# A change to a kernel

A Trainium2 kernel in raw Bass. Each change is traced through the code before it is run; then its result is given, and at the end why.

## The inputs

From the reference program:

~~~python
kernel_name = 'mk_seq_postln_d1_jaxref_r8_02c4b4'
_drawn_inputs = setup_inputs
def setup_inputs(seed: int=0):
    np.random.seed(seed)
    _w = jnp.asarray
    def _L0_attn_setup():
        import jax, jax.numpy as jnp
        import numpy as np
        DIM = 128
        HEADS = 16
        DIM_HEAD = DIM // HEADS
        LATENT = DIM // 4
        SCALE = DIM_HEAD ** (-0.5)
        key = jax.random.key(seed)
        ks = jax.random.split(key, 8)
        B, S = (2, 256)
        init = lambda k, shape, fan_in: jax.random.normal(k, shape, jnp.float32) * fan_in ** (-0.5)
        return {'x': jax.random.normal(ks[0], (B, S, DIM), jnp.float32), 'Wq': init(ks[1], (DIM, DIM), DIM), 'bq': jnp.zeros((DIM,), jnp.float32), 'Wl': init(ks[2], (DIM, LATENT), DIM), 'bl': jnp.zeros((LATENT,), jnp.float32), 'Wk': init(ks[3], (LATENT, DIM), LATENT), 'bk': jnp.zeros((DIM,), jnp.float32), 'Wv': init(ks[4], (LATENT, DIM), LATENT), 'bv': jnp.zeros((DIM,), jnp.float32), 'Wo': init(ks[5], (DIM, DIM), DIM), 'bo': jnp.zeros((DIM,), jnp.float32)}
    _L0_attn_in = _L0_attn_setup()
    def _L0_ffn_setup():
        import jax, jax.numpy as jnp
        import numpy as np
        B, L, H, E, FF, C = (4, 256, 128, 8, 512, 2)
        key = jax.random.key(seed)
        ks = jax.random.split(key, 6)
        s = 0.02
        return {'x': jax.random.normal(ks[0], (B, L, H), dtype=jnp.float32), 'Wg': jax.random.normal(ks[1], (H, E), dtype=jnp.float32) * s, 'W1': jax.random.normal(ks[2], (E, H, FF), dtype=jnp.float32) * s, 'b1': jnp.zeros((E, FF), dtype=jnp.float32), 'W2': jax.random.normal(ks[3], (E, FF, H), dtype=jnp.float32) * s, 'b2': jnp.zeros((E, H), dtype=jnp.float32)}
    _L0_ffn_in = _L0_ffn_setup()
    _d = {'L0_attn_x': _L0_attn_in['x'], 'L0_attn_Wq': _L0_attn_in['Wq'], 'L0_attn_bq': _L0_attn_in['bq'], 'L0_attn_Wl': _L0_attn_in['Wl'], 'L0_attn_bl': _L0_attn_in['bl'], 'L0_attn_Wk': _L0_attn_in['Wk'], 'L0_attn_bk': _L0_attn_in['bk'], 'L0_attn_Wv': _L0_attn_in['Wv'], 'L0_attn_bv': _L0_attn_in['bv'], 'L0_attn_Wo': _L0_attn_in['Wo'], 'L0_attn_bo': _L0_attn_in['bo'], 'L0_ffn_Wg': _L0_ffn_in['Wg'], 'L0_ffn_W1': _L0_ffn_in['W1'], 'L0_ffn_b1': _L0_ffn_in['b1'], 'L0_ffn_W2': _L0_ffn_in['W2'], 'L0_ffn_b2': _L0_ffn_in['b2']}
    _x0 = _d['L0_attn_x']
    _d['L0_attn_x'] = jax.random.normal(jax.random.fold_in(jax.random.key(seed), 1), (16, 256, 128), dtype=_x0.dtype)
    del _x0
    return _d
def setup_inputs(seed=0):
    import zlib
    import numpy as np
    out = dict(_drawn_inputs(seed))
    spreads = {'L0_attn_bq': (0.0, 0.436),
     'L0_attn_bl': (0.0, 0.1),
     'L0_attn_bk': (0.0, 0.8),
     'L0_attn_bv': (0.0, 0.1),
     'L0_attn_bo': (0.0, 0.1),
     'L0_ffn_b1': (0.0, 0.427),
     'L0_ffn_b2': (0.0, 0.1)}
    factors = {}
    for name, (base, spread) in spreads.items():
        noise = np.random.default_rng([zlib.crc32(name.encode()), seed]).standard_normal(out[name].shape)
        drawn = base * np.exp(spread * noise) if base else spread * noise
        out[name] = jnp.asarray(drawn.astype(out[name].dtype))
    for name, factor in factors.items():
        out[name] = (out[name] * factor).astype(out[name].dtype)
    return out
~~~

## The kernel

This version passes the check below. Parts that the changes do not touch are left out, as marked.

~~~python
from contextlib import ExitStack
import concourse.bass as bass
from concourse import mybir
P = 128
ALU = mybir.AluOpType
ACT = mybir.ActivationFunctionType
AX = mybir.AxisListType.X
F32 = mybir.dt.float32
F32R = mybir.dt.float32r
BF16 = mybir.dt.bfloat16
F16 = mybir.dt.float16
I32 = mybir.dt.int32
U32 = mybir.dt.uint32
BATCHES, SEQ, D = 16, 256, 128
HEADS, DH, LATENT = 16, 8, 32
EXPERTS, FF = 8, 512
TOKENS = BATCHES * SEQ
CAPACITY = TOKENS * 2 // EXPERTS
TILES = TOKENS // P
PAIRS = BATCHES // 2
NPART = TILES * EXPERTS
SCALE = DH ** -0.5
EPS = 1e-5
NR = NG = 4
TERMS = 3
GATED = D + EXPERTS
CHUNKS = CAPACITY // P
SEARCH_STEPS = 12
FBLK = FF // P
GROUPS = [(0, 2), (2, 6)]
HOT_TILES = [16, 4]
HOT_PARTS = [TILES // tiles for tiles in HOT_TILES]
EARLY_TURN = (1, 6)
BLOCKS = [[(0, 2)], [(2, 4), (6, 2)]]
TURN_CHUNK = 3
ID_BASE = TOKENS // 2
ALL_HEADS = BATCHES * HEADS
LEAD = 14
AFTER_PV = LEAD + HEADS + 2
PREP_AT = {"xT": -9, "latent": -7, "k": -4, "q": 0, "v": 25}
MAX_AT = 5
TAIL_AT = {"norm": 3, "oT": 6, "y": 10, "xcT": 14, "logits": 18}
STATS_AT, RAW_AT, WG_AT = 12, 2, 10
SLOTS, LOAD_X_AT = 3, 4
N_PERMS = 4 * 2
PREP_STEPS = 2 * HEADS
def schedule():
    at = {}
    for p in range(1, PAIRS):
        for job, step in PREP_AT.items():
            at.setdefault(PREP_STEPS * (p - 1) + (step if p > 1 else max(step, 0)), []).append((job, p))
    for m in range(BATCHES * NG):
        at.setdefault(NR * m + MAX_AT, []).append(("max", m))
    for b in range(BATCHES):
        for job, step in TAIL_AT.items():
            at.setdefault(HEADS * b + AFTER_PV + step, []).append((job, b))
    return at
JOBS_AT = schedule()
PROLOGUE = [(job, 0) for job in PREP_AT]
NUMBER = {job: n for n, job in enumerate(PROLOGUE + [job for step in sorted(JOBS_AT) for job in JOBS_AT[step]])}
STEPS = max(JOBS_AT) + 1
class Count:
    def __init__(self):
        self.value = 0
    def next(self):
        self.value += 1
        return self.value
def head_of(r, gg):
    return 2 * NG * (r // 2) + 2 * gg + r % 2
def post_ln_layer(nc, x, Wq, bq, Wl, bl, Wk, bk, Wv, bv, Wo, bo, Wg, W1, b1, W2, b2, out):
    with ExitStack() as ctx:
        def sb(name, shape, dt=F32):
            return ctx.enter_context(nc.sbuf_tensor(name, shape, dt))
        def psum(name, shape):
            return ctx.enter_context(nc.psum_tensor(name, shape, F32))
        def sem(name):
            return ctx.enter_context(nc.semaphore(name))
        q_split = nc.dram_tensor("q_split", [2, NR, 1 + TERMS, DH, NG, 2, SEQ], F32, kind="Internal").ap()
        k_split = nc.dram_tensor("k_split", [2, NR, 1 + TERMS, DH, NG, 2, SEQ], F32, kind="Internal").ap()
        x1_table = nc.dram_tensor("x1_table", [TOKENS, GATED], F32, kind="Internal").ap()
        summed = nc.dram_tensor("summed", [TOKENS, D], F32, kind="Internal").ap()
        banks = psum("banks", [P, 8, 512])
        ps_first, ps_job = banks[:, 0:3], banks[:, 3:5]
        ps_second = banks[:, 5:7]
        ps_pv = banks[:, 7].rearrange("p (r i) -> p r i", r=2)
        ps_up, ps_turn = banks[:, 0:4], banks[:, 4]
        ps_a = ps_job[:, 0]
        ident = sb("ident", [P, P])
        ones = sb("ones", [P, P])
        eps_col, warm = sb("eps_col", [P, 1]), sb("warm", [P, 1])
        wq_nat, wq = sb("wq_nat", [P, P]), sb("wq", [P, P])
        wk_nat, wk = sb("wk_nat", [LATENT, P]), sb("wk", [LATENT, P])
        wl, wv = sb("wl", [P, LATENT]), sb("wv", [LATENT + 1, P])
        wo, wg = sb("wo", [P, P]), sb("wg", [P, EXPERTS])
        bias_rows = sb("bias_rows", [1, 2, P])
        bo_all = sb("bo_all", [P, P])
        bias_perm = sb("bias_perm", [1, 2, P])
        bl_col = sb("bl_col", [LATENT, 1])
        bq_col, bk_col = sb("bq_col", [P, 1]), sb("bk_col", [P, 1])
        b1_rows, b1_cols = sb("b1_rows", [EXPERTS * FBLK, P]), sb("b1_cols", [P, EXPERTS * FBLK])
        b2_all = sb("b2_all", [P, EXPERTS, D])
        wgc = sb("wgc", [P, EXPERTS])
        rows = sb("rows", [P, TILES, GATED])
        xT = sb("xT", [P, 2 * SEQ])
        latT = sb("latT", [LATENT + 1, 2 * SEQ])
        kq_full = sb("kq_full", [P, 2, 2 * SEQ])
        k_full, q_full = kq_full[:, 0], kq_full[:, 1]
        k_hi, k_lo = sb("k_hi", [P, 2 * SEQ], F32R), sb("k_lo", [P, 2 * SEQ], F32R)
        q_hi, q_lo = sb("q_hi", [P, 2 * SEQ], F32R), sb("q_lo", [P, 2 * SEQ], F32R)
        v_stage = sb("v_stage", [P, 4, D])
        v_ones = sb("v_ones", [P, 2, 2, HEADS, 32])
        q_stack = sb("q_stack", [P, SLOTS, NR, NG, SEQ], F32R)
        k_stack = sb("k_stack", [P, 2, NG, 2, SEQ], F32R)
        row_max = sb("row_max", [P, NG, 2 * NR])
# ... lines 115 to 118 left out
        o_nat, oT = sb("o_nat", [P, 2, D]), sb("oT", [P, SEQ])
# ... lines 120 to 122 left out
        xcT = sb("xcT", [P, SEQ])
# ... lines 124 to 126 left out
        late_in, experts_in = sem("late_in"), sem("experts_in")
        weights_in, consts_set, perm_done = sem("weights_in"), sem("consts_set"), sem("perm_done")
        bias_made, bias_out, warmed = sem("bias_made"), sem("bias_out"), sem("warmed")
        k_half_in = [sem(f"k_half_in{b}") for b in range(2)]
        zeros_set, blocks_out, padding_set = sem("zeros_set"), [sem(f"blocks_out{i}") for i in range(2)], sem("padding_set")
        x_in = [sem(f"x_in{p}") for p in range(PAIRS)]
        job_full, job_free = [sem(f"job_full{i}") for i in range(2)], [sem(f"job_free{i}") for i in range(2)]
        b1_out = sem("b1_out")
        rows_biased, latent_one = sem("rows_biased"), sem("latent_one")
        hi_done, k_hi_done, q_hi_done = sem("hi_done"), sem("k_hi_done"), sem("q_hi_done")
        k_cut, q_cut = sem("k_cut"), sem("q_cut")
        k_stored, q_stored = sem("k_stored"), sem("q_stored")
        q_in, k_in = [sem(f"q_in{i}") for i in range(SLOTS)], [sem(f"k_in{i}") for i in range(2)]
        shift_in = [sem(f"shift_in{i}") for i in range(NG)]
        first_full, first_free = sem("first_full"), sem("first_free")
        second_full, exp_done = sem("second_full"), sem("exp_done")
        v_ready, pv_done, o_copied = sem("v_ready"), sem("pv_done"), sem("o_copied")
        den_done, stats_done = sem("den_done"), sem("stats_done")
        indices_set, linked_step = sem("indices_set"), sem("linked_step")
# ... lines 146 to 172 left out
        def by_group(flat):
            return [flat[:, TILES * 32 * first:TILES * 32 * (first + n)].rearrange("p (t e s) -> p t e s", t=TILES, e=n)
                    for first, n in GROUPS]
# ... lines 176 to 206 left out
        SCATTERED = 16 * CHUNKS
        block = ctx.enter_context(nc.Block())
        def product_of(first, n):
            at = {0: ps_second[:, 0, 0:64], 2: ps_second[:, 1, 0:128], 6: ps_second[:, 0, 64:128]}[first]
            return at[0:32 * n]
        def bank_of(job):
            return ps_job[:, NUMBER[job] % 2]
        def last_free(engine, job):
            if NUMBER[job] >= 2:
                engine.wait_ge(job_free[NUMBER[job] % 2], NUMBER[job] // 2)
        def made(engine, job):
            engine.wait_ge(job_full[NUMBER[job] % 2], NUMBER[job] // 2 + 1)
        def copied_out(engine, job):
            engine.wait_ge(job_free[NUMBER[job] % 2], NUMBER[job] // 2 + 1)
        x_tiled = x.rearrange("b (s p) d -> p (b s) d", p=P)
        summed_rows = summed.rearrange("(p t) d -> p t d", p=P)
        out_rows = out.rearrange("b s d -> (b s) d").rearrange("(p t) d -> p t d", p=P)
        N_WEIGHTS, N_LATE, N_EXPERTS, N_BLOCKS = 8, 3, 2, 3
        BY_DVE = 2
        QT = TILES // 4
        @block.sync
        def _(sp):
            sp.dma_start(rows[:, 0:4, 0:D], x_tiled[:, 0:4]).then_inc(x_in[0], 16)
            for dst, src in ((wl[:], Wl), (bl_col[:], bl.unsqueeze(1)), (wk_nat[:], Wk),
                             (wv[LATENT:LATENT + 1], bv.unsqueeze(0))):
                sp.dma_start(dst, src).then_inc(weights_in, 16)
            def write_blocks(ring):
                block_of = lambda split, first, last: split[ring, :, 0, first:last].rearrange("r d g s i -> r (d g s i)")
                sp.dma_start(block_of(q_split, 0, DH), probs[0:NR * 2 * DH, 0:2]).then_inc(blocks_out[ring], 16)
                sp.dma_start(block_of(k_split, 1, DH), probs[0:NR * 2 * (DH - 1), 0:2]).then_inc(blocks_out[ring], 16)
                sp.dma_start(block_of(k_split, 0, 1), probs[0:NR * 2, 2:4]).then_inc(blocks_out[ring], 16)
            sp.wait_ge(zeros_set, 2)
            write_blocks(0)
            sp.dma_start(rows[:, 4:8, 0:D], x_tiled[:, 4:8]).then_inc(x_in[1], 16)
            late_loads = [(bo_all[:], bo.unsqueeze(0).to_broadcast([P, D])), (wo[:], Wo), (wg[:], Wg)]
            assert len(late_loads) == N_LATE
            for dst, src in late_loads:
                sp.dma_start(dst, src).then_inc(late_in, 16)
            def load_shift(m):
                b, r = divmod(m, NR)
                copied_out(sp, ("max", m))
                sp.dma_start(q_stack[32 * r:32 * r + 1, b % SLOTS, r].rearrange("p g i -> p (g i)").bitcast(F32),
                             shift_t[:, r].bitcast(F32)).then_inc(shift_in[r], 16)
            def load_w1(e, side):
                sp.dma_start(w1_buf[:, side], W1[e]).then_inc(w1_in[side], 16)
            def load_w2(e, side):
                sp.dma_start(w2_buf[:, side], W2[e].rearrange("(c f) h -> f c h", f=P)).then_inc(w2_in[side], 16)
            write_blocks(1)
            expert_loads = [(b2_all[:], b2.rearrange("e h -> (e h)").unsqueeze(0).to_broadcast([P, EXPERTS * D])),
                            (b1_rows[:], b1.rearrange("e (c f) -> (e c) f", f=P))]
            for m in range(BATCHES * NG):
                load_shift(m)
            for dst, src in expert_loads:
                sp.dma_start(dst, src).then_inc(experts_in, 16)
            for side in range(2):
                load_w1(side, side)
                load_w2(side, side)
            sp.wait_ge(rows_scaled, TILES)
            sp.dma_start(summed.rearrange("(t p) d -> p t d", p=P), rows[:, :, 0:D]).then_inc(sum_out, 16)
            sp.wait_ge(gates_made, 1)
            sp.dma_start(x1_table.rearrange("(t p) d -> p t d", p=P), rows[:]).then_inc(table_out, 16)
            for e in range(2, EXPERTS):
                sp.wait_ge(up_full, 8 * (e - 1))
                load_w1(e, e % 2)
                sp.wait_ge(down_full, 2 * (e - 1))
                load_w2(e, e % 2)
            for e in range(EXPERTS):
                sp.wait_ge(scattered[e], SCATTERED)
            for q in range(4):
                sp.dma_start(xc_all[:, q * QT:(q + 1) * QT], summed_rows[:, q * QT:(q + 1) * QT]).then_inc(f_in[q], 16)
            for q in range(4):
                sp.wait_ge(f_done, (QT - BY_DVE) * (q + 1))
                sp.wait_ge(f_done_too, BY_DVE * (q + 1))
                sp.dma_start(out_rows[:, q * QT:(q + 1) * QT], xc_all[:, q * QT:(q + 1) * QT]).then_inc(f_out, 16)
            sp.wait_ge(f_out, 64)
        @block.gpsimd
        def _(pool):
# ... lines 284 to 322 left out
            def load_k(p):
                if p >= 2:
                    pool.wait_ge(second_full, 2 * HEADS * (p - 1))
                if p == 1:
                    pool.wait_ge(blocks_out[1], 16 * N_BLOCKS)
                pool.wait_ge(k_stored, 16 * TERMS * (p + 1))
                g.dma_start(k_stack[:, p % 2].rearrange("p g s i -> p (g s i)").bitcast(F32),
                            k_split[p % 2].rearrange("r t d g s i -> (r t d) (g s i)")).then_inc(k_in[p % 2], 16)
            def load_q(b):
                if b == 2:
                    pool.wait_ge(padding_set, SLOTS)
                if b >= SLOTS:
                    pool.wait_ge(second_full, HEADS * (b - SLOTS + 1))
                pool.wait_ge(q_stored, 16 * TERMS * (b // 2 + 1))
                for r in range(NR):
                    g.dma_start(q_stack[32 * r:32 * r + 32, b % SLOTS, r].bitcast(F32),
                                q_split[b // 2 % 2, r, :, :, :, b % 2].rearrange("t d g i -> (t d) g i")
                                ).then_inc(q_in[b % SLOTS], 16)
            def copy_v(b):
                side = b % 2
                if b >= 2:
                    pool.wait_ge(pv_done, NG * (b - 1))
                src = v_stage[:, 2 * side:2 * side + 2].rearrange("p j (h d) -> p j h d", h=HEADS)
                for i in range(2):
                    at = i * (DH + 1)
                    g.tensor_copy(v_ones[:, side, :, i::2, at:at + DH], src[:, :, i::2]).then_inc(v_ready, 1)
            def add_bias(p):
                these = rows[:, 4 * p:4 * p + 4, 0:D]
                g.tensor_tensor(these, these, bo_all[:].unsqueeze(1).to_broadcast([P, 4, D]),
                                ALU.add).then_inc(rows_biased, 1)
            g.iota(part_i[:], pattern=[[0, 2]], base=0, channel_multiplier=1).then_inc(indices_set, 1)
            g.iota(col_i[:, 0], pattern=[[0, 16], [1, EXPERTS]], base=0, channel_multiplier=0).then_inc(indices_set, 1)
# ... lines 355 to 362 left out
            pool.wait_ge(blocks_out[0], 16 * N_BLOCKS)
            for b in range(2):
                pool.wait_ge(k_stored, 16 * TERMS)
                g.dma_start(k_stack[:, 0, :, b].bitcast(F32),
                            k_split[0, :, :, :, :, b].rearrange("r t d g i -> (r t d) g i")).then_inc(k_half_in[b], 16)
                pool.wait_ge(padding_set, b + 1)
                load_q(b)
            copied_out(pool, ("v", 0))
            copy_v(0)
            pool.wait_ge(late_in, 16 * N_LATE)
            made(pool, ("xT", 0))
            add_bias(0)
            for p in range(1, PAIRS):
                made(pool, ("xT", p))
                add_bias(p)
                split(p)
                if p > 1:
                    copied_out(pool, ("v", p - 1))
                    copy_v(2 * p - 2)
# ... lines 382 to 388 left out
            for part in range(HOT_PARTS[0]):
                ts = slice(part * HOT_TILES[0], (part + 1) * HOT_TILES[0])
                pool.wait_ge(hot_b_made, part + 1)
                ids = token_id[:, ts].unsqueeze(2).unsqueeze(3).to_broadcast([P, HOT_TILES[0], GROUPS[0][1], 32])
                g.tensor_tensor(hot_b[0][:, ts], hot_b[0][:, ts], ids, ALU.mult).then_inc(hot_id_made[0], 1)
            every, halves = range(CHUNKS), (range(CHUNKS // 2), range(CHUNKS // 2, CHUNKS))
            def gather(e, chunks=every):
                side = e % 2
                if e >= 2:
                    pool.wait_ge(turned, 2 * (e - 1))
                    pool.wait_ge(gates_kept, e - 1)
                for c in chunks:
                    g.indirect_dma_start(taken[:, side, c], None, x1_table,
                                         bass.IndirectOffsetOnAxis(ap=index[:, e, c:c + 1], axis=0)
                                         ).then_inc(taken_in[2 * side + c // 4], 16)
            def scatter(e, chunks=every):
                if e:
                    pool.wait_ge(scattered[e - 1], SCATTERED)
                for c in chunks:
                    pool.wait_ge(y_made, CHUNKS * e + c + 1)
                    g.indirect_dma_start(summed, bass.IndirectOffsetOnAxis(ap=index[:, e, c:c + 1], axis=0),
                                         y_out[:, e % 2, c], None, compute_op=ALU.add).then_inc(scattered[e], 16)
            pool.wait_ge(found, 1)
            pool.wait_ge(table_out, 16)
# ... lines 413 to 424 left out
            scatter(EXPERTS - 2)
            scatter(EXPERTS - 1)
        @block.scalar
        def _(act):
            s = nc.scalar
            for dst, src in ((wq_nat[:], Wq), (bias_rows[:, 0], bq.unsqueeze(0)), (bias_rows[:, 1], bk.unsqueeze(0)),
                             (wv[0:LATENT], Wv)):
                act.dma_start(dst, src).then_inc(weights_in, 16)
            def evacuate(job, n):
                if job not in ("xT", "latent", "k", "q", "v", "oT", "xcT"):
                    return
                made(act, (job, n))
                bank = bank_of((job, n))
                if job == "xT":
                    ins = s.copy(xT[:], bank)
                elif job == "latent":
                    ins = s.activation(latT[0:LATENT], bank[0:LATENT], ACT.Identity, bias=bl_col[:, 0:1])
                elif job in ("k", "q"):
                    full, col, cut_sem = (k_full, bk_col, k_cut) if job == "k" else (q_full, bq_col, q_cut)
                    if n:
                        act.wait_ge(cut_sem, n)
                    ins = s.activation(full, bank, ACT.Identity, bias=col[:, 0:1])
                elif job == "v":
                    if n:
                        act.wait_ge(v_ready, 4 * n)
                    ins = s.copy(v_stage[:].rearrange("p a b -> p (a b)"), bank)
                elif job == "oT":
                    ins = s.copy(oT[:], bank[:, 0:SEQ])
                else:
                    ins = s.copy(xcT[:], bank[:, 0:SEQ])
                ins.then_inc(job_free[NUMBER[(job, n)] % 2], 1)
            act.wait_ge(consts_set, 3)
            s.activation(warm[:], eps_col[:, 0:1], ACT.Exp).then_inc(warmed, 1)
            evacuate("xT", 0)
            act.wait_ge(weights_in, 16 * N_WEIGHTS)
            act.wait_ge(bias_out, 1)
            for job, n in PROLOGUE[1:]:
                evacuate(job, n)
            for step in range(STEPS):
                p, k = divmod(step - LOAD_X_AT, PREP_STEPS)
                if k == 0 and 2 <= p + 2 < PAIRS:
                    act.dma_start(rows[:, 4 * p + 8:4 * p + 12, 0:D], x_tiled[:, 4 * p + 8:4 * p + 12]).then_inc(x_in[p + 2], 16)
                for job, n in JOBS_AT.get(step, []):
                    evacuate(job, n)
                head = step - LEAD
                b, k = divmod(head - RAW_AT - 2, HEADS)
                if k == 0 and 1 <= b <= BATCHES:
                    act.wait_ge(pv_done, NG * b)
                    if b >= 2:
                        made(act, ("norm", b - 2))
# ... lines 475 to 478 left out
                m, r = divmod(head, NR)
                act.wait_ge(second_full, head + 1)
                if r == 0 and m >= 2:
                    act.wait_ge(pv_done, m - 1)
                s.activation(probs[:, NR * (m % 2) + r], ps_second[:, head % 2], ACT.Exp, scale=SCALE).then_inc(exp_done, 1)
            act.wait_ge(var_made, 1)
            s.activation(rstd[:], var_all[:], ACT.Sqrt, bias=eps_col[:, 0:1], scale=1.0 / D).then_inc(var_rooted, 1)
            act.wait_ge(means_made, 1)
            for t in range(TILES):
                s.activation(rows[:, t, 0:D], xc_all[:, t], ACT.Identity, scale=rstd[:, t:t + 1],
                             bias=neg_mean[:, t:t + 1]).then_inc(rows_scaled, 1)
            act.wait_ge(lg_made, 1)
            s.activation(rows[:, :, D:GATED], lg[:], ACT.Sigmoid).then_inc(gates_made, 1)
            for part in range(HOT_PARTS[1]):
                act.wait_ge(hot_b_made, HOT_PARTS[0] + part + 1)
                for t in range(part * HOT_TILES[1], (part + 1) * HOT_TILES[1]):
                    flat = hot_b[1][:, t].rearrange("p e s -> p (e s)")
                    ins = s.activation(flat, flat, ACT.Copy, scale=token_id[:, t:t + 1])
                ins.then_inc(hot_id_made[1], 1)
            act.wait_ge(b1_out, 1)
            for blk in range(2 * EXPERTS):
                for f in range(FBLK):
                    act.wait_ge(up_full, FBLK * blk + f + 1)
                    if f == 0 and blk >= 2:
                        act.wait_ge(down_full, blk - 1)
                    col = FBLK * (blk // 2) + f
                    s.activation(hT[:, blk % 2, f], ps_up[:, f], ACT.Gelu, bias=b1_cols[:, col:col + 1]).then_inc(gelu_done, 1)
            def normalise(q):
                act.wait_ge(f_biased, q + 1)
                for t in range(QT * q, QT * (q + 1) - BY_DVE):
                    s.activation(xc_all[:, t], xc_all[:, t], ACT.Identity, scale=f_rstd[:, t:t + 1],
                                 bias=f_bias[:, t:t + 1]).then_inc(f_done, 1)
            for q in range(4):
                act.wait_ge(f_averaged, QT * (q + 1))
                s.activation(f_sd[:, q * QT:(q + 1) * QT].unsqueeze(2), f_mv[:, q * QT:(q + 1) * QT, 1:2], ACT.Sqrt,
                             bias=eps_col[:, 0:1]).then_inc(f_rooted, 1)
                if q:
                    normalise(q - 1)
            normalise(3)
        @block.tensor
        def _(pe):
            t_ = nc.tensor
            pe.wait_ge(consts_set, 2)
            def run_job(job, n):
                last_free(pe, (job, n))
                bank = bank_of((job, n))
                if job == "xT":
                    pe.wait_ge(x_in[n], 16)
                    for c in range(4):
                        mm = t_.transpose(bank[:, c * P:(c + 1) * P], rows[:, 4 * n + c, 0:D], ident[:])
                elif job == "latent":
                    copied_out(pe, ("xT", n))
                    mm = t_.matmul(bank[0:LATENT, :], wl[:], xT[:], start=True, stop=True)
                elif job == "k":
                    copied_out(pe, ("latent", n))
                    mm = t_.matmul(bank, wk[:], latT[0:LATENT], start=True, stop=True)
                elif job == "q":
                    mm = t_.matmul(bank, wq[:], xT[:], start=True, stop=True)
                elif job == "v":
                    for c in range(4):
                        o = bank[:, c * D:(c + 1) * D]
                        mm = t_.matmul(o, latT[:, c * P:(c + 1) * P], wv[:], start=True, stop=True)
                elif job == "max":
                    pe.wait_ge(first_free, NR * (n + 1))
                    mm = t_.transpose(bank[0:2 * NR, 0:P], row_max[:, n % NG], ident[:])
                elif job == "norm":
                    pe.wait_ge(o_copied, n + 1)
                    for i in range(2):
                        for slot_ in range(2):
                            mm = t_.transpose(bank[:, (2 * i + slot_) * P:(2 * i + slot_ + 1) * P],
                                              oT_raw[:, slot_, i * P:(i + 1) * P], ident[:])
                elif job == "oT":
                    copied_out(pe, ("norm", n))
                    for i in range(2):
                        mm = t_.transpose(bank[:, i * P:(i + 1) * P], o_nat[:, i], ident[:])
                elif job == "y":
                    copied_out(pe, ("oT", n))
                    for i in range(2):
                        o = bank[:, i * D:(i + 1) * D]
                        mm = t_.matmul(o, oT[:, i * P:(i + 1) * P], wo[:], start=True, stop=True)
                elif job == "xcT":
                    copied_out(pe, ("y", n))
                    for i in range(2):
                        mm = t_.transpose(bank[:, i * P:(i + 1) * P], xc_all[:, 2 * n + i], ident[:])
                else:
                    copied_out(pe, ("xcT", n))
                    for i in range(2):
                        mm = t_.matmul(bank[:, i * EXPERTS:(i + 1) * EXPERTS], xcT[:, i * P:(i + 1) * P], wgc[:],
                                       start=True, stop=True)
                mm.then_inc(job_full[NUMBER[(job, n)] % 2], 1)
# ... lines 569 to 584 left out
            def second_pass(u):
                b, head = divmod(u, HEADS)
                r, gg = divmod(head, NG)
                ring, side = b // 2 % 2, b % 2
                if gg == 0:
                    pe.wait_ge(shift_in[r], 16 * (b + 1))
                if u >= 2:
                    pe.wait_ge(exp_done, u - 1)
                for j in range(2):
                    mm = t_.matmul(ps_second[:, u % 2, j * SEQ:(j + 1) * SEQ], k_stack[:, ring, gg, side, j * P:(j + 1) * P],
                                   q_stack[:, b % SLOTS, r, gg], start=True, stop=True)
                mm.then_inc(second_full, 1)
# ... lines 597 to 603 left out
                for j in range(2):
                    for gg in range(NG):
                        mm = t_.matmul(ps_pv[32 * gg:32 * gg + 32, r // 2], v_ones[:, b % 2, j, head_of(r, gg)],
                                       probs[:, NG * (m % 2) + gg, j * SEQ:(j + 1) * SEQ],
                                       start=(j == 0 and r % 2 == 0), stop=(j == 1 and r % 2 == 1),
                                       tile_position=(0, 32 * gg), skip_group_check=True)
                mm.then_inc(pv_done, 1)
            run_job("xT", 0)
            pe.wait_ge(weights_in, 16 * N_WEIGHTS)
            pe.wait_ge(perm_done, N_PERMS)
            pe.wait_ge(latent_one, 1)
            for i in range(2):
                mm = t_.matmul(ps_pv[:, 0, i:i + 1], bias_perm[:, i], ones[0:1, 0:1], start=True, stop=True)
            mm.then_inc(bias_made, 1)
            for job, n in PROLOGUE[1:]:
                run_job(job, n)
            pe.wait_ge(bias_out, 1)
            for step in range(STEPS):
                for job, n in JOBS_AT.get(step, []):
                    run_job(job, n)
                if step == WG_AT:
                    pe.wait_ge(late_in, 16 * N_LATE)
                    t_.matmul(ps_pv[:, 0, 0:EXPERTS], ones[:], wg[:], start=True, stop=True).then_inc(wg_summed, 1)
                if step < ALL_HEADS:
                    first_pass(step)
                head = step - LEAD
# ... lines 630 to 638 left out
            t_.transpose(ps_second[:, 0, 0:EXPERTS * FBLK], b1_rows[:],
                         ident[0:EXPERTS * FBLK, 0:EXPERTS * FBLK]).then_inc(tensor_step, 1)
            pe.wait_ge(lg_made, 1)
            for i in range(2):
# ... lines 643 to 645 left out
            pe.wait_ge(vector_step, stepped.next())
            t_.transpose(ps_pv[0:1, 0, 0:P], abs_col[:], ident[:]).then_inc(tensor_step, 1)
            pe.wait_ge(vector_step, stepped.next())
            t_.matmul(ps_a[:, 0:1], ones[0:1, :], bound[:], start=True, stop=True).then_inc(tensor_step, 1)
            for n in range(SEARCH_STEPS):
                pe.wait_ge(counted, 3 * n + 3)
                t_.matmul(ps_pv[:, 0, 0:3], same_eb[:], counts[:], start=True, stop=True).then_inc(totalled, 1)
            pe.wait_ge(vector_step, stepped.next())
            t_.matmul(ps_a[:, 0:2 * EXPERTS], ones[:], lo_hi[:].rearrange("p a e -> p (a e)"), start=True,
                      stop=True).then_inc(tensor_step, 1)
            pe.wait_ge(vector_step, stepped.next())
            t_.matmul(ps_pv[:, 0, 0:EXPERTS], ones_b[:], gt_sum[:], start=True, stop=True).then_inc(tensor_step, 1)
            def prefix(mask, which):
                flat = mask[:].rearrange("p t e -> p (t e)")
# ... lines 660 to 674 left out
            def turn(blk):
                e, hb = divmod(blk, 2)
                pe.wait_ge(taken_in[2 * (e % 2) + hb], 64 * (e // 2 + 1))
                if blk:
                    pe.wait_ge(turned_copied, blk)
                for c in range(4):
                    mm = t_.transpose(ps_turn[:, c * P:(c + 1) * P], taken[:, e % 2, 4 * hb + c, 0:D], ident[:])
                mm.then_inc(turned, 1)
# ... lines 683 to 707 left out
            def up(blk, fs):
                e, hb = divmod(blk, 2)
                if fs[0] == 0:
                    if hb == 0:
                        pe.wait_ge(w1_in[e % 2], 16 * (e // 2 + 1))
                    pe.wait_ge(turned_copied, blk + 1)
                for f in fs:
                    if blk:
                        pe.wait_ge(gelu_done, FBLK * blk + f - 3)
                    t_.matmul(ps_up[:, f], w1_buf[:, e % 2, f * P:(f + 1) * P], taken_t[blk % 2], start=True,
                              stop=True).then_inc(up_full, 1)
            def down(blk):
                e, hb = divmod(blk, 2)
# ... lines 721 to 734 left out
            for blk in range(1, 2 * EXPERTS):
                up(blk - 1, (2, 3))
                up(blk, (0, 1))
                down(blk - 1)
            up(2 * EXPERTS - 1, (2, 3))
            down(2 * EXPERTS - 1)
        @block.vector
        def _(dve):
            v = nc.vector
            v.memset(latT[LATENT:LATENT + 1], 1.0).then_inc(latent_one, 1)
            v.memset(q_stack[:, 0].bitcast(F32), 0.0).then_inc(padding_set, 1)
            dve.wait_ge(weights_in, 16 * N_WEIGHTS)
            for nat, perm in ((wq_nat[:], wq[:]), (wk_nat[:], wk[:]), (bias_rows[:, 0], bias_perm[:, 0]),
                              (bias_rows[:, 1], bias_perm[:, 1])):
                for slot_ in range(2):
                    half = slice(slot_ * D // 2, (slot_ + 1) * D // 2)
                    v.tensor_copy(perm[:, half].rearrange("p (h d g) -> p h d g", h=2, d=DH),
                                  nat[:, half].rearrange("p (g h d) -> p h d g", g=NG, h=2)).then_inc(perm_done, 1)
            dve.wait_ge(bias_made, 1)
            v.tensor_copy(bq_col[:], ps_pv[:, 0, 0:1])
            v.tensor_copy(bk_col[:], ps_pv[:, 0, 1:2]).then_inc(bias_out, 1)
            def take_maxima(u):
                m, r = divmod(u, NR)
                dve.wait_ge(first_full, u + 1)
                if r == 0 and m >= NG:
                    made(dve, ("max", m - NG))
                v.tensor_reduce(row_max[:, m % NG, 2 * r:2 * r + 2], ps_first[:, u % 3].rearrange("p (i j) -> p i j", i=2),
                                AX, ALU.max).then_inc(first_free, 1)
            def evacuate(job, n):
                if job not in ("max", "norm", "y", "logits"):
                    return
                made(dve, (job, n))
                bank = bank_of((job, n))
                if job == "max":
                    if n >= NG:
                        dve.wait_ge(shift_in[n % NG], 16 * (n // NG))
                    ins = v.tensor_scalar(shift_t[:, n % NG], bank[0:2 * NR, 0:P], -1.0, None, ALU.mult)
                elif job == "norm":
                    raw = bank.rearrange("p (x c) -> p x c", c=32)[:, :, 0:2 * (DH + 1)].rearrange("p x (h c) -> p x h c", h=2)
                    dens = den[:].rearrange("p (x h) -> p x h", h=2)
                    v.reciprocal(dens.unsqueeze(3), raw[:, :, :, DH:DH + 1]).then_inc(den_done, 1)
                    dve.wait_ge(den_done, n + 1)
                    if n:
                        made(dve, ("oT", n - 1))
                    ins = v.tensor_tensor(o_nat[:].rearrange("p i (y h d) -> p (i y) h d", h=2, d=DH), raw[:, :, :, 0:DH],
                                          dens.unsqueeze(3).to_broadcast([P, 2 * DH, 2, DH]), ALU.mult)
                elif job == "y":
                    dve.wait_ge(rows_biased, n // 2 + 1)
                    ins = v.tensor_tensor(xc_all[:, 2 * n:2 * n + 2], bank[:, 0:2 * D].rearrange("p (i d) -> p i d", i=2),
                                          rows[:, 2 * n:2 * n + 2, 0:D], ALU.add)
                else:
                    ins = v.tensor_copy(logits[:, 2 * n:2 * n + 2], bank[:, 0:2 * EXPERTS].rearrange("p (i e) -> p i e", i=2))
                ins.then_inc(job_free[NUMBER[(job, n)] % 2], 1)
            def take_stats(b):
                copied_out(dve, ("y", b))
                for i in range(2):
                    v.bn_stats(stats[:, 2 * b + i], xc_all[:, 2 * b + i]).then_inc(stats_done, 1)
# ... lines 792 to 797 left out
            v.tensor_copy(token_id[:], token_i[:])
            v.tensor_scalar(part_i[:, 0:1], part_i[:, 0:1], EXPERTS - 1, None, ALU.bitwise_and).then_inc(linked_step, 1)
            dve.wait_ge(linked_step, linked.next())
            v.tensor_scalar(part_i[:, 1:2], part_i[:, 1:2], 3, None, ALU.arith_shift_right).then_inc(linked_step, 1)
            dve.wait_ge(linked_step, linked.next())
            v.tensor_copy(part_f[:], part_i[:]).then_inc(linked_step, 1)
            dve.wait_ge(linked_step, linked.next())
            v.tensor_scalar(same_e[:], col_i[:, 0], part_f[:, 0:1], None, ALU.is_equal).then_inc(linked_step, 1)
            dve.wait_ge(linked_step, linked.next())
            v.tensor_copy(same_eb[:], same_e[:]).then_inc(linked_step, 1)
# ... lines 808 to 928 left out
            def one_hot(group, part):
                ts = slice(part * HOT_TILES[group], (part + 1) * HOT_TILES[group])
                shape = [P, HOT_TILES[group] * GROUPS[group][1], 32]
                for hot, bits, done in ((hot_b, slot_b, hot_b_made), (hot_a, slot_a, hot_a_made)):
                    v.tensor_tensor(hot[group][:, ts].rearrange("p t e s -> p (t e) s"),
                                    iota32[:].unsqueeze(1).to_broadcast(shape),
                                    bits[group][:, ts].rearrange("p t e -> p (t e)").unsqueeze(2).to_broadcast(shape),
                                    ALU.is_equal).then_inc(done, 1)
            def pick(group):
                dve.wait_ge(tensor_step, read.next())
                for first, n in BLOCKS[group]:
                    for e in range(n):
                        rows_e = slice(32 * e, 32 * e + 32)
                        ins = v.tensor_copy(picked[rows_e, first // 3], product_of(first, n)[rows_e, rows_e])
                ins.then_inc(vector_step, 1)
                dve.wait_ge(vector_step, sent.next())
            def number(group):
                first, n = GROUPS[group]
                dve.wait_ge(tensor_step, read.next())
                v.tensor_scalar(index[:, first:first + n].rearrange("p e c -> p (e c)"),
                                ps_a[:, CHUNKS * first:CHUNKS * (first + n)], float(ID_BASE), None,
                                ALU.add).then_inc(found, 1)
            def copy_turned(blk):
                e, hb = divmod(blk, 2)
                dve.wait_ge(turned, blk + 1)
                v.tensor_copy(taken_t[blk % 2], ps_turn).then_inc(turned_copied, 1)
                if hb:
                    if e >= 2:
                        dve.wait_ge(y_made, CHUNKS * (e - 1))
                    v.tensor_copy(gates[:, e % 2].unsqueeze(2), taken[:, e % 2, :, D + e:D + e + 1]).then_inc(gates_kept, 1)
# ... lines 959 to 973 left out
            def scales(q):
                part = slice(QT * q, QT * (q + 1))
                dve.wait_ge(f_rooted, q + 1)
                v.reciprocal(f_rstd[:, part], f_sd[:, part]).then_inc(f_inverted, 1)
                dve.wait_ge(f_inverted, q + 1)
                v.scalar_tensor_tensor(out=f_bias[:, part].unsqueeze(2), in0=f_mv[:, part, 0:1], scalar=-1.0,
                                       in1=f_rstd[:, part].unsqueeze(2), op0=ALU.mult, op1=ALU.mult).then_inc(f_biased, 1)
                for t in range(QT * (q + 1) - BY_DVE, QT * (q + 1)):
                    v.tensor_scalar(xc_all[:, t], xc_all[:, t], f_mv[:, t, 0:1], f_rstd[:, t:t + 1], ALU.subtract,
                                    ALU.mult).then_inc(f_done_too, 1)
# ... lines 984 to 1010 left out
_INS = ['L0_attn_x', 'L0_attn_Wq', 'L0_attn_bq', 'L0_attn_Wl', 'L0_attn_bl', 'L0_attn_Wk', 'L0_attn_bk',
        'L0_attn_Wv', 'L0_attn_bv', 'L0_attn_Wo', 'L0_attn_bo', 'L0_ffn_Wg', 'L0_ffn_W1', 'L0_ffn_b1',
        'L0_ffn_W2', 'L0_ffn_b2']
def kernel(**inputs):
# ... lines 1015 to 1020 left out
    for name in _INS:
        a = _np.ascontiguousarray(inputs[name])
        arrays[f"in_{name}"] = a
        args.append(nc.dram_tensor(f"in_{name}", a.shape, _mybir.dt.from_np(a.dtype), kind="ExternalInput").ap())
    out = nc.dram_tensor("out", (BATCHES, SEQ, D), F32, kind="ExternalOutput").ap()
# ... lines 1026 to 1028 left out
~~~

## The check

Each version is built for the chip and then run in the instruction-level simulator with its race detector on. The run must end, and the outputs must be finite and agree with the reference within bounds. A version can fail by a data race, a semaphore race, a deadlock, NaN or inf, wrong values, a read of memory that it has not written, or a refusal by the build. The simulator fills memory that was never written with NaN and refuses most reads of bytes that still belong to an earlier tile. The race detector takes semaphore waits and drains, with what follows from them, as order. Queue order serves between TensorE's matmuls and transposes, except in the row-tile case below; on another engine it does not order a compute instruction's write after an earlier compute instruction's read, whatever the distance. It also counts as data races, when nothing orders them, two engines on one PSUM bank and 32-partition quadrant, reads included; two matmuls from different row tiles of one tiling mode into one bank and quadrant; and two Pool instructions in which different Q7 cores both read or both write the same 16 partitions, the cores being counted from each operand's start partition. A wait on an engine's compute instruction covers its earlier compute instructions. Most reads of SBUF or PSUM bytes last written under another tensor's name are refused, padding included.

## Change 1, to the kernel above

~~~diff
--- before.py
+++ after.py
@@ -37,7 +37,7 @@
 ALL_HEADS = BATCHES * HEADS
 LEAD = 14
 AFTER_PV = LEAD + HEADS + 2
-PREP_AT = {"xT": -9, "latent": -7, "k": -4, "q": 0, "v": 25}
+PREP_AT = {"xT": -6, "k": -4, "q": -1, "v": 25}
 MAX_AT = 5
 TAIL_AT = {"norm": 3, "oT": 6, "y": 10, "xcT": 14, "logits": 18}
 STATS_AT, RAW_AT, WG_AT = 12, 2, 10
@@ -95,14 +95,16 @@
         bias_rows = sb("bias_rows", [1, 2, P])
         bo_all = sb("bo_all", [P, P])
         bias_perm = sb("bias_perm", [1, 2, P])
-        bl_col = sb("bl_col", [LATENT, 1])
+        bl_col = sb("bl_col", [LATENT + 1, 1])
         bq_col, bk_col = sb("bq_col", [P, 1]), sb("bk_col", [P, 1])
         b1_rows, b1_cols = sb("b1_rows", [EXPERTS * FBLK, P]), sb("b1_cols", [P, EXPERTS * FBLK])
         b2_all = sb("b2_all", [P, EXPERTS, D])
         wgc = sb("wgc", [P, EXPERTS])
         rows = sb("rows", [P, TILES, GATED])
         xT = sb("xT", [P, 2 * SEQ])
-        latT = sb("latT", [LATENT + 1, 2 * SEQ])
+        wlT, fused = sb("wlT", [LATENT, P]), sb("fused", [P, 2, P])
+        wk_x, wv_x = fused[:, 0], fused[:, 1]
+        bv_col, wo_bv = sb("bv_col", [P, 1]), sb("wo_bv", [P, P])
         kq_full = sb("kq_full", [P, 2, 2 * SEQ])
         k_full, q_full = kq_full[:, 0], kq_full[:, 1]
         k_hi, k_lo = sb("k_hi", [P, 2 * SEQ], F32R), sb("k_lo", [P, 2 * SEQ], F32R)
@@ -133,6 +135,8 @@
         job_full, job_free = [sem(f"job_full{i}") for i in range(2)], [sem(f"job_free{i}") for i in range(2)]
         b1_out = sem("b1_out")
         rows_biased, latent_one = sem("rows_biased"), sem("latent_one")
+        wl_turned, wl_copied, fused_made, fused_copied = sem("wl_turned"), sem("wl_copied"), sem("fused_made"), sem("fused_copied")
+        wo_scaled, bo_summed, bo_ready = sem("wo_scaled"), sem("bo_summed"), sem("bo_ready")
         hi_done, k_hi_done, q_hi_done = sem("hi_done"), sem("k_hi_done"), sem("q_hi_done")
         k_cut, q_cut = sem("k_cut"), sem("q_cut")
         k_stored, q_stored = sem("k_stored"), sem("q_stored")
@@ -227,7 +231,7 @@
         @block.sync
         def _(sp):
             sp.dma_start(rows[:, 0:4, 0:D], x_tiled[:, 0:4]).then_inc(x_in[0], 16)
-            for dst, src in ((wl[:], Wl), (bl_col[:], bl.unsqueeze(1)), (wk_nat[:], Wk),
+            for dst, src in ((wl[:], Wl), (bl_col[0:LATENT], bl.unsqueeze(1)), (wk_nat[:], Wk),
                              (wv[LATENT:LATENT + 1], bv.unsqueeze(0))):
                 sp.dma_start(dst, src).then_inc(weights_in, 16)
             def write_blocks(ring):
@@ -369,7 +373,7 @@
                 load_q(b)
             copied_out(pool, ("v", 0))
             copy_v(0)
-            pool.wait_ge(late_in, 16 * N_LATE)
+            pool.wait_ge(bo_ready, 1)
             made(pool, ("xT", 0))
             add_bias(0)
             for p in range(1, PAIRS):
@@ -431,14 +435,12 @@
                              (wv[0:LATENT], Wv)):
                 act.dma_start(dst, src).then_inc(weights_in, 16)
             def evacuate(job, n):
-                if job not in ("xT", "latent", "k", "q", "v", "oT", "xcT"):
+                if job not in ("xT", "k", "q", "v", "oT", "xcT"):
                     return
                 made(act, (job, n))
                 bank = bank_of((job, n))
                 if job == "xT":
                     ins = s.copy(xT[:], bank)
-                elif job == "latent":
-                    ins = s.activation(latT[0:LATENT], bank[0:LATENT], ACT.Identity, bias=bl_col[:, 0:1])
                 elif job in ("k", "q"):
                     full, col, cut_sem = (k_full, bk_col, k_cut) if job == "k" else (q_full, bq_col, q_cut)
                     if n:
@@ -457,7 +459,7 @@
             s.activation(warm[:], eps_col[:, 0:1], ACT.Exp).then_inc(warmed, 1)
             evacuate("xT", 0)
             act.wait_ge(weights_in, 16 * N_WEIGHTS)
-            act.wait_ge(bias_out, 1)
+            act.wait_ge(bias_out, 2)
             for job, n in PROLOGUE[1:]:
                 evacuate(job, n)
             for step in range(STEPS):
@@ -526,18 +528,15 @@
                     pe.wait_ge(x_in[n], 16)
                     for c in range(4):
                         mm = t_.transpose(bank[:, c * P:(c + 1) * P], rows[:, 4 * n + c, 0:D], ident[:])
-                elif job == "latent":
+                elif job == "k":
                     copied_out(pe, ("xT", n))
-                    mm = t_.matmul(bank[0:LATENT, :], wl[:], xT[:], start=True, stop=True)
-                elif job == "k":
-                    copied_out(pe, ("latent", n))
-                    mm = t_.matmul(bank, wk[:], latT[0:LATENT], start=True, stop=True)
+                    mm = t_.matmul(bank, wk_x, xT[:], start=True, stop=True)
                 elif job == "q":
                     mm = t_.matmul(bank, wq[:], xT[:], start=True, stop=True)
                 elif job == "v":
                     for c in range(4):
                         o = bank[:, c * D:(c + 1) * D]
-                        mm = t_.matmul(o, latT[:, c * P:(c + 1) * P], wv[:], start=True, stop=True)
+                        mm = t_.matmul(o, xT[:, c * P:(c + 1) * P], wv_x, start=True, stop=True)
                 elif job == "max":
                     pe.wait_ge(first_free, NR * (n + 1))
                     mm = t_.transpose(bank[0:2 * NR, 0:P], row_max[:, n % NG], ident[:])
@@ -610,14 +609,22 @@
                 mm.then_inc(pv_done, 1)
             run_job("xT", 0)
             pe.wait_ge(weights_in, 16 * N_WEIGHTS)
+            t_.transpose(ps_pv[0:LATENT, 1, 0:P], wl[:], ident[:]).then_inc(wl_turned, 1)
             pe.wait_ge(perm_done, N_PERMS)
             pe.wait_ge(latent_one, 1)
-            for i in range(2):
-                mm = t_.matmul(ps_pv[:, 0, i:i + 1], bias_perm[:, i], ones[0:1, 0:1], start=True, stop=True)
-            mm.then_inc(bias_made, 1)
+            t_.matmul(ps_pv[:, 0, 0:1], bias_perm[:, 0], ones[0:1, 0:1], start=True, stop=True)
+            t_.matmul(ps_pv[:, 0, 1:2], bias_perm[:, 1], ones[0:1, 0:1], start=True, stop=False)
+            t_.matmul(ps_pv[:, 0, 1:2], wk[:], bl_col[0:LATENT], start=False, stop=True)
+            t_.matmul(ps_pv[:, 0, 2:3], wv[:], bl_col[:], start=True, stop=True).then_inc(bias_made, 1)
+            pe.wait_ge(wl_copied, 1)
+            t_.matmul(ps_second[:, 0, 0:P], wlT[:], wk[:], start=True, stop=True)
+            t_.matmul(ps_second[:, 0, P:2 * P], wlT[:], wv[0:LATENT], start=True, stop=True).then_inc(fused_made, 1)
+            pe.wait_ge(fused_copied, 1)
             for job, n in PROLOGUE[1:]:
                 run_job(job, n)
-            pe.wait_ge(bias_out, 1)
+            pe.wait_ge(bias_out, 2)
+            pe.wait_ge(wo_scaled, 1)
+            t_.matmul(ps_pv[:, 1, 0:D], ones[:], wo_bv[:], start=True, stop=True).then_inc(bo_summed, 1)
             for step in range(STEPS):
                 for job, n in JOBS_AT.get(step, []):
                     run_job(job, n)
@@ -741,7 +748,7 @@
         @block.vector
         def _(dve):
             v = nc.vector
-            v.memset(latT[LATENT:LATENT + 1], 1.0).then_inc(latent_one, 1)
+            v.memset(bl_col[LATENT:LATENT + 1], 1.0).then_inc(latent_one, 1)
             v.memset(q_stack[:, 0].bitcast(F32), 0.0).then_inc(padding_set, 1)
             dve.wait_ge(weights_in, 16 * N_WEIGHTS)
             for nat, perm in ((wq_nat[:], wq[:]), (wk_nat[:], wk[:]), (bias_rows[:, 0], bias_perm[:, 0]),
@@ -750,9 +757,19 @@
                     half = slice(slot_ * D // 2, (slot_ + 1) * D // 2)
                     v.tensor_copy(perm[:, half].rearrange("p (h d g) -> p h d g", h=2, d=DH),
                                   nat[:, half].rearrange("p (g h d) -> p h d g", g=NG, h=2)).then_inc(perm_done, 1)
+            dve.wait_ge(wl_turned, 1)
+            v.tensor_copy(wlT[:], ps_pv[0:LATENT, 1, 0:P]).then_inc(wl_copied, 1)
             dve.wait_ge(bias_made, 1)
             v.tensor_copy(bq_col[:], ps_pv[:, 0, 0:1])
             v.tensor_copy(bk_col[:], ps_pv[:, 0, 1:2]).then_inc(bias_out, 1)
+            v.tensor_copy(bv_col[:], ps_pv[:, 0, 2:3]).then_inc(bias_out, 1)
+            dve.wait_ge(fused_made, 1)
+            v.tensor_copy(fused[:].rearrange("p a b -> p (a b)"), ps_second[:, 0, 0:2 * P]).then_inc(fused_copied, 1)
+            dve.wait_ge(bias_out, 2)
+            dve.wait_ge(late_in, 16 * N_LATE)
+            v.tensor_scalar(wo_bv[:], wo[:], bv_col[:, 0:1], None, ALU.mult).then_inc(wo_scaled, 1)
+            dve.wait_ge(bo_summed, 1)
+            v.tensor_tensor(bo_all[:], bo_all[:], ps_pv[:, 1, 0:D], ALU.add).then_inc(bo_ready, 1)
             def take_maxima(u):
                 m, r = divmod(u, NR)
                 dve.wait_ge(first_full, u + 1)
~~~

### Trace

1. Hunks in order.
- `PREP_AT`: drops "latent"; xT -6, k -4, q -1, v 25; renumbers `NUMBER`, hence `ps_job` banks 3/4 and `job_full`/`job_free` counts.
- `bl_col` grows to [33,1]; `latT` replaced by `wlT` [32,128], `fused` [128,2,128], `bv_col`, `wo_bv`.
- Seven new semaphores.
- SP loads bl into `bl_col[0:32]`.
- Pool waits `bo_ready` instead of `late_in`.
- ACT: latent evacuation removed; waits `bias_out` 2.
- PE jobs: k uses `wk_x`, `xT`; v uses `xT`, `wv_x`.
- PE prologue: transpose into `ps_pv[0:32,1]`, four bias matmuls into `ps_pv[:,0,0:3]`, two into `ps_second[:,0]` (bank 5), one into `ps_pv[:,1,0:D]`.
- DVE: memset of `bl_col[32:33]`; copies to `wlT`, `bv_col`, `fused`; `wo_bv`; `bo_all` update.

2. Layout. `ps_pv = banks[:, 7].rearrange("p (r i) -> p r i", r=2)`: `ps_pv[:,0]` is columns 0..255 and `ps_pv[:,1]` columns 256..511 of the same bank 7. The Trainium skill, page "PSUM — Partial Sum Buffer", states that two engines on one bank and quadrant collide even at disjoint columns; the check counts that as a data race.

3. PE prologue in order: `run_job("xT",0)` (bank 3); wait `weights_in` 128; transpose T into bank 7, partitions 0..31, columns 256..383, `wl_turned`=1; wait `perm_done` 8; wait `latent_one` 1; matmuls M1..M4 into bank 7, partitions 0..127, columns 0, 1, 1, 2, `bias_made`=1 on M4; only then `pe.wait_ge(wl_copied, 1)`.

4. DVE prologue in order: memsets; wait `weights_in`; 4×2 = 8 permuting copies, `perm_done` 1..8, matching `N_PERMS`; wait `wl_turned` 1; copy C `v.tensor_copy(wlT[:], ps_pv[0:LATENT, 1, 0:P])`, `wl_copied`=1; wait `bias_made` 1.

5. Is C (DVE read, bank 7, quadrant 0) ordered against M1..M4 (PE writes, bank 7, quadrants 0..3)?
- C before M1 needs a PE wait that covers C: on `wl_copied` or on a later DVE compute instruction, directly or through another engine. Of the waits ahead of M1, `perm_done` 8 and `latent_one` are raised before C in DVE's queue, and `weights_in` by the weight DMAs, which do not wait for C. The `wl_copied` wait stands after M4.
- M4 before C needs `bias_made`, which DVE awaits after C. `wl_turned` covers only T and earlier PE work.
Both sides are released by the same event, the eighth permuting copy: PE passes `perm_done` 8 and issues M1..M4, while DVE goes straight on to C. No printed line orders them, and both blocks are printed in full there. This is a bank-and-quadrant conflict between TensorE and VectorE.

6. Operand legality, since a refusal would come earlier.
- T: input `wl` [128,32], output [32,128] fp32 in PSUM, identity 128×128; consistent.
- M3: stationary `wk` [32,128], moving `bl_col[0:32]` [32,1], output [128,1].
- M4: `wv` [33,128] against `bl_col` [33,1], both from partition 0.
- Fused: `wlT` [32,128] stationary, `wk`/`wv[0:32]` moving, outputs 128 columns each, within bank 5.
- Memset of `bl_col[32:33]` starts at a quadrant boundary; the DMA writes partitions 0..31 only, so the bytes are disjoint.
- `tensor_tensor(bo_all, bo_all, ps_pv[:,1,0:D])` has one PSUM input, the permitted maximum. `tensor_scalar` takes `bv_col` as an fp32 pointer scalar from partition 0.
- Space per partition: `latT` frees 2048 bytes; new tensors take 512+1024+4+512 = 2052.
- M2 (K=1, start) with M3 (K=32, no start) form one group; all M operands begin at partition 0, so the row position is the same. No refusal follows from the printed lines.

7. Written-bits in bank 7. M1 start clears the bank's bits and leaves T's data intact. M2 start writes column 1 and sets its bit; M3 adds to it: bk + Wkᵀbl, both in permuted order (`bias_perm[:,1]`, `wk`). M4 start clears bits only; column 2 = Wvᵀbl + bv through the ones row. Values are right.

8. Algebra. `wk_x` = wlTᵀ·wk = Wl·Wk, `wv_x` = Wl·Wv. v now lacks its bias; softmax weights sum to one, so the bias reaches y as bv_eff·Wo. `wo_bv[p,:]` = wo[p,:]·bv_col[p], summed over p by `ones`. The pairing of `wo` rows with natural v columns agrees if `o_nat` is natural, as the unpermuted `wo` in job "y" requires. Equal up to rounding.

9. Remaining prologue order.
- DVE reads of bank 7 columns 0..2 follow `bias_made`; the next PE write there (`bo_summed` matmul) follows `bias_out` 2 and `wo_scaled`, which also cover C.
- Fused matmuls wait `wl_copied`; the copy waits `fused_made`; jobs wait `fused_copied`, which also frees bank 5 for `second_pass`.
- `bv_col` write to read on DVE: `dve.wait_ge(bias_out, 2)`. `wo`, `bo_all` loads: `late_in` 48.
- No cycle: `wo_scaled` needs only `fused_made`, `bias_out`, `late_in`; `late_in` DMAs need `zeros_set`. Pool's `bo_ready` comes after `copied_out(pool, ("v",0))`; `bo_summed` follows PE's prologue jobs, whose evacuations are on ACT. Where `split(0)` sits against these waits is left out; PE's prologue does not wait on it.

10. Second bank-7 question: DVE reads `ps_pv[:,1,0:D]` for `bo_all`, and at step 10 PE writes `ps_pv[:,0,0:EXPERTS]`. PE runs job ("max",0) at step 5 with `pe.wait_ge(first_free, 4)`; `take_maxima` is only defined after the `bo_all` add, so its increments come later in DVE's queue and cover that read. Closed.

11. Renumbered jobs. Prologue: xT 0, k 1, q 2, v 3; `last_free` for q waits `job_free[0]` 1, for v `job_free[1]` 1. Pair 1: xT, k, q clamp to step 0 (numbers 4, 5, 6), v at 25. Pair 2: xT 26, k 28, q 31, v 57. Pair 7: xT 186, k 188, q 191, v 217. v now reads `xT`, so is `xT` overwritten too early? ACT's copy of ("xT",p+1) waits `made`, which covers earlier PE work; v(p) at 32(p−1)+25 precedes xT(p+1) at 32(p−1)+26 in PE's queue. The old -9 would have broken this; -6 holds. q and v read `xT` after k's `copied_out(pe, ("xT", n))`. The removed latent block took only that wait, and k inherits it. Jobs remain evacuated by two engines with the same alternation rule; timing against `first_pass` and `split` is partly left out.

12. Weighing. The conflict of step 5 lacks an ordering on every schedule and lies in the prologue, before any other changed access of concern. Legality, values, waits and the renumbering close on printed lines. The forecast is a data race on PSUM bank 7, quadrant 0, between the `wlT` copy and the bias matmuls.

Verdict before the run: it fails with a data race (chance of passing: 5 in 100).

### Result

The version failed with a data race.

~~~text
PsumBankConflict: PSUM bank conflict (core 0): PE WRITE(banks) and the earlier DVE READ(banks) both use PSUM bank 7, partitions 0-31, and nothing orders them: the earlier instruction is DVE instruction #11 and engine PE is only synchronized with DVE instructions through #10.
Prior Instruction I-5824 : DVE TensorCopy wait:S[wl_turned]>=1 out=[dt.float32@wlT_set:[[128, 32], [1, 128]]] in=[dt.float32@banks_set+3840:[[4096, 32], [1, 128]]]  update:S[wl_copied]++1
Current Instruction I-2163 :  PE Matmult wait:S[latent_one]>=1 out=[dt.float32@banks_set+3584:[[4096, 128], [1, 1]]] in=[dt.float32@ones_set:[[128, 1], [1, 1]], dt.float32@bias_perm_set:[[256, 1], [1, 128]]] start_tensor_calc=True stop_tensor_calc=True tile_size=(32, 128) tile_position=(0, 0) 
~~~

## Trying a fix

Step 5 found this: the message's DVE #11 is the `wlT` copy, reading bank 7, partitions 0-31. PE's current instruction is the first bias matmul, synchronized with DVE only through #10 by `latent_one` and `perm_done`. The wait on `wl_copied` must precede all four bias matmuls.

~~~diff
--- before.py
+++ after.py
@@ -613,9 +613,9 @@
             pe.wait_ge(perm_done, N_PERMS)
             pe.wait_ge(latent_one, 1)
+            pe.wait_ge(wl_copied, 1)
             t_.matmul(ps_pv[:, 0, 0:1], bias_perm[:, 0], ones[0:1, 0:1], start=True, stop=True)
             t_.matmul(ps_pv[:, 0, 1:2], bias_perm[:, 1], ones[0:1, 0:1], start=True, stop=False)
             t_.matmul(ps_pv[:, 0, 1:2], wk[:], bl_col[0:LATENT], start=False, stop=True)
             t_.matmul(ps_pv[:, 0, 2:3], wv[:], bl_col[:], start=True, stop=True).then_inc(bias_made, 1)
-            pe.wait_ge(wl_copied, 1)
             t_.matmul(ps_second[:, 0, 0:P], wlT[:], wk[:], start=True, stop=True)
             t_.matmul(ps_second[:, 0, P:2 * P], wlT[:], wv[0:LATENT], start=True, stop=True).then_inc(fused_made, 1)
~~~

The moved wait orders the copy's read before all four bias matmuls and still protects the later reads of `wlT`. No cycle arises: the copy needs `wl_turned`, which the earlier transpose raises, and DVE awaits `bias_made` only afterwards. No count or space changes. What remains is what the first fault may hide: left-out split and attention code after the renumbering, and fp32 rounding of the fused products reaching expert selection. A pass is likely. Chance of passing: 84 in 100.

The patched version passed the check.

The run confirms that waiting on `wl_copied` before the bias matmuls clears the conflict, and that no second fault stops this check; the patched version was not run on a chip. This is a cure. "must precede all four" is too strong: `dve.wait_ge(bias_made, 1)` moved above the copy would also order them, since the matmuls leave the transposed data intact (not run).

## Why change 1 failed

The rule is in the Trainium skill, page "PSUM — Partial Sum Buffer": two engines on one bank and quadrant collide even at disjoint columns. By that page a chip would raise `PSUM_COLLISION` when the two overlap, and the read can return wrong data for `wlT` (not run). Before the change, VectorE's prologue read bank 7 only after `dve.wait_ge(bias_made, 1)`.

The trace in hindsight. Step 5 decided it, on the layout of step 2. Step 11 is right in "The old -9 would have broken this": ("xT", p+1) at -9 falls at step 32(p−1)+23, before v(p) at 32(p−1)+25, so `xT` could be overwritten before v(p) reads it (not run). Steps 9 and 11 leaned on left-out `split` and `first_pass`, and step 8 on an assumed order of `o_nat`. The patched version only moves one wait, so its pass settles those doubts and the legality of step 6 for this check. No second fault was named.

To carry over. When a change borrows spare PSUM columns as scratch, resolve each view such as `ps_pv[:, 1]` to its bank and quadrant. Then check that the evacuating read is ordered by waits, directly or through what follows from them, against every access of another engine to that bank and quadrant, not only against those to the same columns.
